# Raw-Bass GNN layer with residual and layernorm: split fp32r matmuls, resident support matrix, per-engine loops and hand-placed semaphores

A Trainium2 kernel in raw Bass, reviewed for correctness before it was run.

## The reference

~~~python
import numpy as np
import jax
import jax.numpy as jnp
def _softmax(x, axis=-1):
    return jax.nn.softmax(x, axis=axis)
def _gelu(x):
    return jax.nn.gelu(x, approximate=True)
def _silu(x):
    return jax.nn.silu(x)
def _sigmoid(x):
    return jax.nn.sigmoid(x)
def _layernorm(x, axis=-1, eps=1e-05):
    m = jnp.mean(x, axis=axis, keepdims=True)
    v = jnp.var(x, axis=axis, keepdims=True)
    return (x - m) / jnp.sqrt(v + eps)
def _scatter_add(tgt, idx, src, axis=0):
    return tgt.at[idx].add(src)
def _segment_sum(src, seg, n):
    return jax.ops.segment_sum(src, seg, n)
kernel_name = 'mk_adj_resnorm_d1_adj_r2_8c7bab'
def setup_inputs(seed: int=0):
    np.random.seed(seed)
    _w = jnp.asarray
    def _rec_inputs():
        import jax
        import jax.numpy as jnp
        _gk = jax.random.key(seed)
        x = 7.22e-05 + 1 * jax.random.normal(jax.random.fold_in(_gk, 1), (4096, 512), jnp.float32)
        _a = jax.random.bernoulli(jax.random.fold_in(_gk, 2), 0.00195312, (4096, 4096))
        _a = jnp.logical_or(_a, jnp.swapaxes(_a, -1, -2))
        _a = jnp.logical_or(_a, jnp.eye(4096, dtype=bool))
        _af = _a.astype(jnp.float32)
        _af = _af * jax.random.uniform(jax.random.fold_in(_gk, 3), (4096, 4096), jnp.float32, 0.05, 1)
        adj = _af
        return (x, adj)
    x, adj = _rec_inputs()
    def _L0_gnn_setup():
        import jax, jax.numpy as jnp
        import numpy as np
        N = 4096
        IN_FEATURES = 512
        OUT_FEATURES = 512
        key = jax.random.key(seed)
        k_x, k_adj, k_w, k_b = jax.random.split(key, 4)
        x = jax.random.normal(k_x, (N, IN_FEATURES), dtype=jnp.float32)
        adj = jax.random.uniform(k_adj, (N, N), dtype=jnp.float32)
        stdv = 1.0 / np.sqrt(OUT_FEATURES)
        weight = jax.random.uniform(k_w, (IN_FEATURES, OUT_FEATURES), dtype=jnp.float32, minval=-stdv, maxval=stdv)
        bias = jax.random.uniform(k_b, (OUT_FEATURES,), dtype=jnp.float32, minval=-stdv, maxval=stdv)
        return {'x': x, 'adj': adj, 'weight': weight, 'bias': bias}
    _L0_gnn_all = _L0_gnn_setup()
    _L0_gnn_in = {k: v for k, v in _L0_gnn_all.items() if k in ('weight', 'bias')}
    del _L0_gnn_all
    return {'x': x, 'adj': adj, 'L0_gnn_weight': _L0_gnn_in['weight'], 'L0_gnn_bias': _L0_gnn_in['bias']}
def reference(x, adj, L0_gnn_weight, L0_gnn_bias):
    import jax
    import jax.numpy as jnp
    def _L0_gnn_ref(x, adj, weight, bias):
        import jax, jax.numpy as jnp
        import numpy as np
        N = 4096
        IN_FEATURES = 512
        OUT_FEATURES = 512
        support = jnp.matmul(x, weight)
        output = jnp.matmul(adj, support)
        return output + bias
    x = _layernorm(x + _L0_gnn_ref(x, adj, L0_gnn_weight, L0_gnn_bias), axis=-1)
    return x
_drawn_inputs = setup_inputs
def setup_inputs(seed=0):
    import zlib
    import numpy as np
    out = dict(_drawn_inputs(seed))
    spreads = {}
    factors = {'L0_gnn_bias': 3.97}
    for name, (base, spread) in spreads.items():
        noise = np.random.default_rng([zlib.crc32(name.encode()), seed]).standard_normal(out[name].shape)
        drawn = base * np.exp(spread * noise) if base else spread * noise
        out[name] = jnp.asarray(drawn.astype(out[name].dtype))
    for name, factor in factors.items():
        out[name] = (out[name] * factor).astype(out[name].dtype)
    return out
~~~

## The kernel

A first version; none has passed the check yet.

The kernel computes layernorm(x + adj @ (x @ W) + bias) in one launch. Each fp32 operand is split into a rounded fp32r part and an fp32r remainder, and three fp32r products stand in for an fp32 matmul. The support matrix stays in SBUF as hi and lo copies, and adjacency chunks stream through a four-slot raw ring and a two-slot split ring. PSUM is used as two halves of four banks, so that draining or normalising one row group overlaps the matmuls of the next.

~~~python
import concourse.bass as bass
from concourse import mybir
from contextlib import ExitStack
P = 128
def gnn_residual_layernorm(nc: bass.Bass, x: bass.AP, xT: bass.AP, adjT: bass.AP, weight: bass.AP,
                           bias: bass.AP, out: bass.AP):
    fp32 = mybir.dt.float32
    fp32r = mybir.dt.float32r
    ALU = mybir.AluOpType
    ACT = mybir.ActivationFunctionType
    N, F = x.shape
    ROWS = adjT.shape[3]
    TILES = ROWS // P
    KB = adjT.shape[2]
    GROUPS = N // ROWS
    X_CHUNKS = F // P // KB
    A_CHUNKS = N // P // KB
    RAW = 4
    PARTS = 2
    XN = GROUPS * X_CHUNKS
    EPS = 1e-5
    DMA = 16
    assert X_CHUNKS == PARTS and A_CHUNKS % RAW == 0 and XN % RAW == 0 and F <= 512
    ctx = ExitStack()
    with ctx:
        def sb(name, shape, dt=fp32):
            return ctx.enter_context(nc.sbuf_tensor(name, shape, dt))
        def sem(name):
            return ctx.enter_context(nc.semaphore(name))
        raw = sb("raw", [P, RAW, KB, ROWS])
        hi = sb("hi", [P, PARTS, KB, ROWS], fp32r)
        lo = sb("lo", [P, PARTS, KB, ROWS], fp32r)
        w_hi = sb("w_hi", [P, F // P, F], fp32r)
        w_lo = sb("w_lo", [P, F // P, F], fp32r)
        s_hi = sb("s_hi", [P, N // P, F], fp32r)
        s_lo = sb("s_lo", [P, N // P, F], fp32r)
        bias_all = sb("bias_all", [P, F])
        rows = sb("rows", [P, 2, TILES, F])
        w_raw = rows[:, 0]
        stats = sb("stats", [P, TILES, 6])
        mean_var = sb("mean_var", [P, TILES, 2])
        std = sb("std", [P, TILES, 1])
        rstd = sb("rstd", [P, TILES, 1])
        eps = sb("eps", [P, 1])
        acc = ctx.enter_context(nc.psum_tensor("acc", [P, 2, TILES, F], fp32))
        w_landed = [sem(f"w_landed{c}") for c in range(X_CHUNKS)]
        raw_landed = [sem(f"raw_landed{r}") for r in range(RAW)]
        bias_landed = sem("bias_landed")
        x_landed = sem("x_landed")
        w_hi_ready = sem("w_hi_ready")
        w_lo_ready = sem("w_lo_ready")
        hi_ready = sem("hi_ready")
        lo_ready = sem("lo_ready")
        tiles_multiplied = sem("tiles_multiplied")
        s_hi_ready = sem("s_hi_ready")
        banks_drained = sem("banks_drained")
        residual_ready = sem("residual_ready")
        eps_ready = sem("eps_ready")
        var_ready = sem("var_ready")
        std_ready = sem("std_ready")
        rstd_ready = sem("rstd_ready")
        normalized = sem("normalized")
        stored = sem("stored")
        last_stored = sem("last_stored")
        x_rows = x.rearrange("(g p t) f -> g p t f", p=P, t=TILES)
        out_rows = out.rearrange("(g p t) f -> g p t f", p=P, t=TILES)
        w_rows = weight.rearrange("(b p) f -> p b f", p=P)
        def x_complete(g, t):
            return g * (X_CHUNKS * TILES) + ((X_CHUNKS - 1) * TILES + t + 1)
        def a_complete(g, t):
            return g * (A_CHUNKS * TILES) + ((XN + A_CHUNKS - 1) * TILES + t + 1)
        block = ctx.enter_context(nc.Block())
        @block.sync
        def _(sp):
            for c in range(X_CHUNKS):
                sp.dma_start(w_raw[:, c * KB:(c + 1) * KB], w_rows[:, c * KB:(c + 1) * KB]).then_inc(w_landed[c], DMA)
                sp.dma_start(raw[:, c], xT[c]).then_inc(raw_landed[c], DMA)
            for r in range(X_CHUNKS, RAW):
                sp.dma_start(raw[:, r], xT[r]).then_inc(raw_landed[r], DMA)
            with sp.Fori(1, XN // RAW) as q:
                for r in range(RAW):
                    sp.wait_ge(lo_ready, q * RAW + (r + 1 - RAW))
                    sp.dma_start(raw[:, r], xT[q * RAW + r]).then_inc(raw_landed[r], DMA)
            with sp.Fori(0, GROUPS * A_CHUNKS // RAW) as q:
                for r in range(RAW):
                    sp.wait_ge(lo_ready, q * RAW + (XN + r + 1 - RAW))
                    sp.dma_start(raw[:, r], adjT[q * RAW + r]).then_inc(raw_landed[r], DMA)
            g = GROUPS - 1
            for t in range(TILES):
                sp.wait_ge(normalized, g * TILES + t + 1)
                sp.dma_start(out_rows[g, :, t], rows[:, g % 2, t]).then_inc(last_stored, DMA)
            sp.wait_ge(last_stored, TILES * DMA)
        @block.gpsimd
        def _(pool):
            nc.gpsimd.memset(eps[:], EPS).then_inc(eps_ready, 1)
            pool.dma_start(bias_all[:], bias.unsqueeze(0).to_broadcast([P, F])).then_inc(bias_landed, DMA)
            pool.wait_ge(bias_landed, DMA)
            pool.wait_ge(w_lo_ready, X_CHUNKS)
            def prepare(g, slot):
                pool.dma_start(rows[:, slot], x_rows[g]).then_inc(x_landed, DMA)
                pool.wait_ge(x_landed, (g + 1) * DMA)
                for t in range(TILES):
                    last = nc.gpsimd.tensor_tensor(rows[:, slot, t], rows[:, slot, t], bias_all[:], ALU.add)
                last.then_inc(residual_ready, 1)
            def store(g, slot):
                pool.wait_ge(normalized, (g + 1) * TILES)
                pool.dma_start(out_rows[g], rows[:, slot]).then_inc(stored, DMA)
                pool.wait_ge(stored, (g + 1) * DMA)
            prepare(0, 0)
            prepare(1, 1)
            with pool.Fori(0, GROUPS // 2 - 1) as i:
                for h in range(2):
                    store(i * 2 + h, h)
                    prepare(i * 2 + (2 + h), h)
            store(GROUPS - 2, 0)
        @block.scalar
        def _(act):
            def split(base, slot, waits=True):
                act.wait_ge(raw_landed[slot], base * (DMA // RAW) + DMA)
                if waits:
                    act.wait_ge(tiles_multiplied, base * TILES + (slot + 1 - PARTS) * TILES)
                nc.scalar.activation(hi[:, slot % PARTS], raw[:, slot], ACT.Copy).then_inc(hi_ready, 1)
            def drain(g, half):
                for t in range(TILES):
                    act.wait_ge(tiles_multiplied, x_complete(g, t))
                    nc.scalar.activation(s_hi[:, g * TILES + t], acc[:, half, t], ACT.Copy).then_inc(s_hi_ready, 1)
            def tile_std(g, t):
                act.wait_ge(var_ready, g * TILES + (t + 1))
                nc.scalar.activation(std[:, t], mean_var[:, t, 1:2], ACT.Sqrt, bias=eps[:]).then_inc(std_ready, 1)
            for c in range(X_CHUNKS):
                act.wait_ge(w_landed[c], DMA)
                nc.scalar.activation(w_hi[:, c * KB:(c + 1) * KB], w_raw[:, c * KB:(c + 1) * KB],
                                     ACT.Copy).then_inc(w_hi_ready, 1)
                split(0, c, waits=False)
            for slot in range(X_CHUNKS, RAW):
                split(0, slot)
            drain(0, 0)
            with act.Fori(1, GROUPS // 2) as q:
                split(q * RAW, 0)
                split(q * RAW, 1)
                drain(q * 2 - 1, 1)
                split(q * RAW, 2)
                split(q * RAW, 3)
                drain(q * 2, 0)
            split(XN, 0)
            split(XN, 1)
            drain(GROUPS - 1, 1)
            split(XN, 2)
            split(XN, 3)
            with act.Fori(XN + RAW, XN + A_CHUNKS, RAW) as n:
                for slot in range(RAW):
                    split(n, slot)
            act.wait_ge(eps_ready, 1)
            with act.Fori(1, GROUPS) as g:
                first = g * A_CHUNKS + XN
                for slot in range(RAW):
                    split(first, slot)
                    if slot >= 1:
                        tile_std(g - 1, slot - 1)
                split(first + RAW, 0)
                tile_std(g - 1, TILES - 1)
                for slot in range(1, RAW):
                    split(first + RAW, slot)
                with act.Fori(2 * RAW, A_CHUNKS, RAW) as c:
                    for slot in range(RAW):
                        split(first + c, slot)
            for t in range(TILES):
                tile_std(GROUPS - 1, t)
        @block.vector
        def _(dve):
            def split(base, slot):
                dve.wait_ge(hi_ready, base + (slot + 1))
                nc.vector.tensor_tensor(lo[:, slot % PARTS], raw[:, slot], hi[:, slot % PARTS].bitcast(fp32),
                                        ALU.subtract).then_inc(lo_ready, 1)
            def drain(g, half):
                for t in range(TILES):
                    dve.wait_ge(s_hi_ready, g * TILES + (t + 1))
                    nc.vector.tensor_tensor(s_lo[:, g * TILES + t], acc[:, half, t],
                                            s_hi[:, g * TILES + t].bitcast(fp32),
                                            ALU.subtract).then_inc(banks_drained, 1)
            def norm(g, half, t):
                k = g * TILES + (t + 1)
                y = rows[:, half, t]
                if t == 0:
                    dve.wait_ge(residual_ready, g + 1)
                dve.wait_ge(tiles_multiplied, a_complete(g, t))
                nc.vector.tensor_tensor(y, acc[:, half, t], y, ALU.add).then_inc(banks_drained, 1)
                dve.wait_ge(banks_drained, k + GROUPS * TILES)
                nc.vector.bn_stats(stats[:, t], y)
                dve.drain()
                nc.vector.bn_aggr(mean_var[:, t], stats[:, t]).then_inc(var_ready, 1)
                dve.wait_ge(std_ready, k)
                nc.vector.reciprocal(rstd[:, t], std[:, t]).then_inc(rstd_ready, 1)
                dve.wait_ge(rstd_ready, k)
                nc.vector.tensor_scalar(y, y, mean_var[:, t, 0:1], rstd[:, t], ALU.subtract,
                                        ALU.mult).then_inc(normalized, 1)
            for c in range(X_CHUNKS):
                dve.wait_ge(w_hi_ready, c + 1)
                nc.vector.tensor_tensor(w_lo[:, c * KB:(c + 1) * KB], w_raw[:, c * KB:(c + 1) * KB],
                                        w_hi[:, c * KB:(c + 1) * KB].bitcast(fp32),
                                        ALU.subtract).then_inc(w_lo_ready, 1)
                split(0, c)
            for slot in range(X_CHUNKS, RAW):
                split(0, slot)
            drain(0, 0)
            with dve.Fori(1, GROUPS // 2) as q:
                split(q * RAW, 0)
                split(q * RAW, 1)
                drain(q * 2 - 1, 1)
                split(q * RAW, 2)
                split(q * RAW, 3)
                drain(q * 2, 0)
            split(XN, 0)
            split(XN, 1)
            drain(GROUPS - 1, 1)
            split(XN, 2)
            split(XN, 3)
            with dve.Fori(XN + RAW, XN + A_CHUNKS, RAW) as n:
                for slot in range(RAW):
                    split(n, slot)
            def group(g, done_half):
                first = g * A_CHUNKS + XN
                for slot in range(RAW):
                    split(first, slot)
                    if slot >= 1:
                        norm(g - 1, done_half, slot - 1)
                split(first + RAW, 0)
                norm(g - 1, done_half, TILES - 1)
                for slot in range(1, RAW):
                    split(first + RAW, slot)
                with dve.Fori(2 * RAW, A_CHUNKS, RAW) as c:
                    for slot in range(RAW):
                        split(first + c, slot)
            with dve.Fori(0, GROUPS // 2 - 1) as i:
                group(i * 2 + 1, 0)
                group(i * 2 + 2, 1)
            group(GROUPS - 1, 0)
            for t in range(TILES):
                norm(GROUPS - 1, 1, t)
        @block.tensor
        def _(pe):
            def chunk(n, slot, half, moving_hi, moving_lo, first, last):
                pe.wait_ge(lo_ready, n + 1)
                for t in range(TILES):
                    cut = slice(t * P, (t + 1) * P)
                    for b in range(KB):
                        start, stop = first and b == 0, last and b == KB - 1
                        nc.tensor.matmul(acc[:, half, t], hi[:, slot, b, cut], moving_hi(b), start=start, stop=False)
                        nc.tensor.matmul(acc[:, half, t], hi[:, slot, b, cut], moving_lo(b), start=False, stop=False)
                        mm = nc.tensor.matmul(acc[:, half, t], lo[:, slot, b, cut], moving_hi(b), start=False,
                                              stop=stop)
                    mm.then_inc(tiles_multiplied, 1)
            def x_group(g, half):
                for c in range(X_CHUNKS):
                    if isinstance(g, int) and g == 0:
                        pe.wait_ge(w_lo_ready, c + 1)
                    chunk(g * X_CHUNKS + c, c % PARTS, half, lambda b: w_hi[:, c * KB + b], lambda b: w_lo[:, c * KB + b],
                          c == 0, c == X_CHUNKS - 1)
            x_group(0, 0)
            x_group(1, 1)
            with pe.Fori(1, GROUPS // 2) as i:
                for half in range(2):
                    pe.wait_ge(banks_drained, i * (2 * TILES) + (half - 1) * TILES)
                    x_group(i * 2 + half, half)
            def a_group(g, half):
                n = g * A_CHUNKS + XN
                def a_chunk(c, slot, first, last):
                    pe.wait_ge(banks_drained, c * KB + KB)
                    chunk(n + c, slot, half, lambda b: s_hi[:, c * KB + b], lambda b: s_lo[:, c * KB + b], first, last)
                pe.wait_ge(banks_drained, (g + (GROUPS - 1)) * TILES)
                for slot in range(PARTS):
                    a_chunk(slot, slot, slot == 0, False)
                with pe.Fori(1, A_CHUNKS // PARTS - 1) as k:
                    for slot in range(PARTS):
                        a_chunk(k * PARTS + slot, slot, False, False)
                for slot in range(PARTS):
                    a_chunk(A_CHUNKS - PARTS + slot, slot, False, slot == PARTS - 1)
            with pe.Fori(0, GROUPS // 2) as i:
                for half in range(2):
                    a_group(i * 2 + half, half)
_OUTS = [((4096, 512), 'float32')]
def _chunks(a, kb=2, permute=False):
    import numpy as _np
    n, k = a.shape
    rows = 512
    if permute:
        v = a.reshape(n // rows, 128, rows // 128, k // (128 * kb), kb, 128).transpose(0, 3, 5, 4, 2, 1)
    else:
        v = a.reshape(n // rows, rows // 128, 128, k // (128 * kb), kb, 128).transpose(0, 3, 5, 4, 1, 2)
    return _np.ascontiguousarray(v).reshape(-1, 128, kb, rows)
def kernel(x, adj, L0_gnn_weight, L0_gnn_bias):
    import numpy as _np
    import concourse.bacc as _bacc
    from concourse import mybir as _mybir
    from concourse.bass_utils import run_bass_kernel_spmd as _run
    nc = _bacc.Bacc("TRN2", target_bir_lowering=False, num_devices=1)
    x, adj = _np.asarray(x), _np.asarray(adj)
    ins = {
        "x": _np.ascontiguousarray(x),
        "xT": _chunks(x),
        "adjT": _chunks(adj, permute=True),
        "weight": _np.ascontiguousarray(L0_gnn_weight),
        "bias": _np.ascontiguousarray(L0_gnn_bias),
    }
    arrays, args = {}, []
    for name, a in ins.items():
        arrays[f"in_{name}_dram"] = a
        args.append(nc.dram_tensor(f"in_{name}_dram", a.shape, _mybir.dt.from_np(a.dtype), kind="ExternalInput").ap())
    for i, (shape, dtype) in enumerate(_OUTS):
        dt = _mybir.dt.from_np(_np.dtype(dtype))
        args.append(nc.dram_tensor(f"out_{i}_dram", shape, dt, kind="ExternalOutput").ap())
    gnn_residual_layernorm(nc, *args)
    r = _run(nc, [arrays], core_ids=[0])
    return r.results[0]["out_0_dram"]
~~~

## The check

The check is the build for the chip, then a run in the instruction-level simulator with its race detector on. The run must end, and the outputs must be finite and agree with the reference within bounds. The ways it can end:

A. it passes
B. a data race: two accesses to the same memory (SBUF, PSUM or DRAM) that nothing orders, a PSUM bank conflict among them
C. a semaphore race: a wait that different increments can meet, or an increment or clear that is not ordered with a wait and can change what the wait sees
D. deadlock or hang: instructions wait on each other for ever, whether the build finds the cycle, the simulator stops, or the run times out
E. NaN or inf turns up in an output or on the way
F. wrong values: finite, but they differ from the reference by more than the check allows
G. a read of memory that was never written or still holds another tile's data, or an access out of bounds
H. the build refuses the kernel: no space, an operand or instruction that the hardware rules do not allow, or a check of the builder such as low-precision accumulation
I. the chip stops the program with an error

## The review, before the run

**Sizes.** ROWS=512, TILES=4, KB=2, GROUPS=8, X_CHUNKS=2, A_CHUNKS=16, XN=16, which gives 144 chunks. SBUF comes to about 194 KiB against roughly 208 KiB usable. `acc` fills exactly eight PSUM banks, one tile per bank.

**raw ring.** SP reloads slot r for chunk n after `lo_ready` ≥ n-3, so chunk n-4 has been consumed. DVE's lo waits `hi_ready`, so ACT's read is covered too. ACT waits `base * (DMA // RAW) + DMA`, which is 16·(base/4+1). Each slot has its own semaphore with one DMA in flight.

**hi/lo ring.** ACT waits `tiles_multiplied` ≥ 4(n-1), so chunk n-2 has left the PE. DVE inherits that order through `hi_ready`. PE waits `lo_ready` ≥ n+1. ACT and DVE each run 16+16+7·16 = 144 splits, matching SP and PE.

**PSUM, x phase.** `x_group(2i, 0)` waits for 8i-4 drains, so groups 0..2i-2 are out. `x_group(2i+1, 1)` waits for 8i. ACT reads a bank after its tile's last matmul, and DVE reads that bank only after `s_hi_ready`, when ACT is on another bank.

**PSUM, adjacency phase.** `(g + (GROUPS - 1)) * TILES` gives 28 for g=0 (x group 6), 32 for g=1 (x group 7) and 36 for g=2 (norm of group 0). All are the previous users of that half. `a_chunk` waits 2c+2 drains, exactly the support blocks it reads. `start` is set once per bank and group.

**Deadlock.** ACT and DVE interleave splits and norms in the same order.
- `split(first, 2)` on ACT needs chunk `first` finished. That chunk needs only a lo already made and drains already counted.
- `norm(g-1, 0)` comes after `split(first, 1)`, whose ACT wait of 4·first already implies that group g-1 is complete.
- `drain(7, 1)` precedes `split(XN, 2)`, and chunk 16 needs only 28 drains.
- Pool's `prepare(g)` waits for the norm and store of g-2, which come earlier.

**rows.** Slot 0 first holds the weights, and Pool waits `w_lo_ready` ≥ 2 before overwriting them. Later reuse waits `normalized` and then `stored`. Group 6 is stored by Pool and group 7 by SP. One increment on the last Pool add covers four adds, since each Q7 core works in order.

**DVE self-dependencies.**
- `y` is guarded by `banks_drained` ≥ k+32.
- `rstd` is guarded by `rstd_ready`.
- The `mean_var` read follows `std_ready`, which implies `var_ready`.
- Reuse of `stats`, `mean_var`, `std` and `rstd` by the next group is covered by those waits and the drain.
- bn_stats to bn_aggr rests on `dve.drain()` alone. The Trainium skill's PSUM page says a drain waits for the engine to go fully idle, so it should order the pair.

**Semaphore counts.** Compute semaphores each have a single producing engine. `last_stored` collects four DMAs but is waited only at its full 64. `x_landed` and `stored` have one DMA in flight.

**Layout.** The permuted adjacency puts row g·512+4p+t at tile t, partition p, matching `"(g p t) f -> g p t f"`. The unpermuted xT makes support block 4g+t hold rows in contraction order, matching `c * KB + b`.

**Numerics.** hi·hi, hi·lo and lo·hi leave only the lo·lo term. 512 columns fit one bn_stats record. Variance is population variance, as in the reference. Eps enters as the Sqrt bias after `eps_ready`. Every byte read has been written.

**Least trust.** The first doubt is the `dve.drain()` edge, if the race detector honours only semaphores. The second is the build: fp32r outputs from ACT and DVE, and register-valued addresses and waits in nested `Fori` loops. No line contradicts either use.

Chances: A 0.73, B 0.08, C 0.03, D 0.03, E 0.01, F 0.03, G 0.01, H 0.07, I 0.01.

Forecast: A

## The result

The version passed the check.

## Why

With N=4096, ROWS=512, TILES=4 and KB=2 there are 16 x chunks and 128 adjacency chunks. SP, ACT, DVE and PE walk the same 144 chunks in the same order; Pool does not touch them. Nothing was run with a part left out, so the broken variants below are not run; they follow from the code.

**Raw ring.** In the adjacency phase, chunk n of the 144 goes into slot n mod 4 after SP's `sp.wait_ge(lo_ready, q * RAW + (XN + r + 1 - RAW))`, that is n-3 subtractions, so chunk n-4 has been read by DVE. ACT read it earlier, because DVE waited for `hi_ready`. One less in that wait would let the DMA land under DVE's read.

**Split ring.** ACT waits for `base * TILES + (slot + 1 - PARTS) * TILES`, which is 4(n-1) finished tiles, so chunk n-2 has left PE. With `slot - PARTS`, ACT could rewrite `hi` while PE still reads it.

**PSUM halves.** The PE waits give 8i-4 and 8i drains in the x phase and 28, 32, 36 and so on in the adjacency phase, which is each half's previous user. These also follow from queue order, since DVE makes the lo of a new group's first chunk only after the drain or norm that frees that half. Likewise, norms of groups 0 to 6 come after `split(first, 1)`, whose ACT wait is already 4·`first` tiles.

The last group has no such cover. The last split only implies that chunk 141 is done, so `dve.wait_ge(tiles_multiplied, a_complete(g, t))`, at 573 to 576, alone orders PE's final writes before DVE's reads. The total of increments is 576, so the waits can be met.

**ACT and DVE order.** Both write split 0, split 1, tile 0's norm or std, split 2, and so on. If ACT had `tile_std(g - 1, 0)` before `split(first, 1)` while DVE kept its order, ACT would wait for `var_ready` from a norm placed after DVE's split. DVE would wait there for a hi placed after ACT's std. That is a deadlock.

**rows.** Slot 0 begins as `w_raw`. `pool.wait_ge(w_lo_ready, X_CHUNKS)` holds the first x load until both weight halves are subtracted; a wait for one would let the load overwrite the second half under DVE. Later reuse passes through `normalized` and `stored`.

**DVE reading its own results.** The Trainium skill's VectorE page says the pipeline flush after each DVE op does not make a same-engine read-after-write safe. The kernel uses `dve.wait_ge(banks_drained, k + GROUPS * TILES)` before `bn_stats`. Without the `GROUPS * TILES` offset the 32 support drains would already satisfy it, and `y` could be read early. `rstd` has its own wait, and `mean_var` is covered through `std_ready`.

**Not settled.** The pass does not show whether the race detector counted `dve.drain()` as the edge from `bn_stats` to `bn_aggr` or needed none. It gives no error margin, so it does not show how much the two lo products contribute or whether fewer would pass. It also does not show whether the PE waits on `banks_drained`, which repeat an order the DVE queue already gives, could be dropped.

## On a chip

The Trainium skill's PSUM page says a drain waits for the engine to go fully idle, which supports `dve.drain()` between `bn_stats` and `bn_aggr`, but no chip run of this pair is shown. How silicon rounds the fp32r outputs of ACT and DVE, and so how close the three-product sum comes to fp32 there, rests on nothing shown.

## The review in hindsight

The forecast was right. What decided it was tying each wait to a chunk or group number: n-3 for the raw ring, 4(n-1) for the split ring, 28, 32 and 36 drains for the adjacency phase, and the remark that ACT's wait of 4·`first` "already implies that group g-1 is complete". That closed the ring and PSUM races; the deadlock question also needed the remark that ACT and DVE interleave splits and norms in the same order. The two doubts it kept, the drain edge and the build, were places where the code alone could not decide. Neither failed in this check, though the pass does not say why the drain pair was accepted.

Two lines are thinner than the rest. "Every byte read has been written" is stated without a trace. "hi·hi, hi·lo and lo·hi leave only the lo·lo term" passes over the fact that `lo` is itself an fp32r tile, so whether the remainder is held exactly was not examined. The review also did not single out the last row group, where no later split covers the norm and `a_complete` is the only order between PE's last writes and DVE's reads of them. The number there is correct, so none of this changed the verdict.

## What to carry to other kernels

In a hand-synchronised ring, turn each wait into the number of the chunk it proves finished, and compare that with the chunk whose slot is about to be overwritten. Check the last trip separately, since waits that earlier trips get for free from queue order may be the only edge there. Where two in-order engines feed each other both ways, compare their statement order line by line. When one semaphore counts two phases, check that the second phase's wait includes the first phase's total.
